# A change to a kernel

A Trainium2 kernel in raw Bass. Each change is traced through the code before it is run; then its result is given, and at the end why.

## The inputs

The reference program's inputs, by name, type and shape:

~~~text
x: float32 [8, 256, 128]
ctx_1024: float32 [8, 256, 128]
mask_BxS2_ik0: int32 [8, 256]
mask_BxSxS2_fk1: float32 [8, 256, 256]
L0_attn_Wq: float32 [128, 128]
L0_attn_Wk: float32 [128, 128]
L0_attn_Wv: float32 [128, 128]
L0_attn_Wo: float32 [128, 128]
L0_xattn_Wq: float32 [128, 128]
L0_xattn_bq: float32 [128]
L0_xattn_Wk: float32 [128, 128]
L0_xattn_bk: float32 [128]
L0_xattn_Wv: float32 [128, 128]
L0_xattn_bv: float32 [128]
L0_xattn_Wo: float32 [128, 128]
L0_xattn_bo: float32 [128]
L0_ffn_w_gate: float32 [512, 128]
L0_ffn_w_up: float32 [512, 128]
L0_ffn_w_down: float32 [128, 512]
L1_attn_norm_w: float32 [4, 128]
L1_attn_norm_b: float32 [4, 128]
L1_attn_in_proj_w: float32 [4, 128, 512]
L1_attn_conv_w: float32 [4, 256, 4]
L1_attn_conv_b: float32 [4, 256]
L1_attn_xproj_w: float32 [4, 256, 96]
L1_attn_dtproj_w: float32 [4, 64, 256]
L1_attn_dtproj_b: float32 [4, 256]
L1_attn_A_log: float32 [4, 256, 16]
L1_attn_skip_D: float32 [4, 256]
L1_attn_out_proj_w: float32 [4, 256, 128]
L1_attn_fn_w: float32 [128]
L1_attn_fn_b: float32 [128]
L1_xattn_w_q: float32 [16, 128, 64]
L1_xattn_w_k: float32 [16, 128, 64]
L1_xattn_w_v: float32 [16, 128, 64]
L1_xattn_w_o: float32 [16, 64, 128]
L1_ffn_router_w: float32 [8, 128]
L1_ffn_router_b: float32 [8]
L1_ffn_expert_w: float32 [8, 128, 128]
L1_ffn_expert_b: float32 [8, 128]
~~~

## The kernel

This version passes the check below. Parts that the changes do not touch are left out, as marked.

~~~python
from contextlib import ExitStack
import concourse.bass as bass
from concourse import mybir
ALU = mybir.AluOpType
ACT = mybir.ActivationFunctionType
AX = mybir.AxisListType
F32 = mybir.dt.float32
BF16 = mybir.dt.bfloat16
I32 = mybir.dt.int32
ds = bass.ds
P = 128
B = 8
# ... lines 13 to 15 left out
CH = 512
# ... lines 17 to 20 left out
F = 512
DI = 256
NS = 16
RANK = 64
TAPS = 4
NBLK = 4
NE = 8
# ... lines 28 to 33 left out
    def sb(self, name, shape, dt=F32):
        return self.ctx.enter_context(self.nc.sbuf_tensor(name, shape, dt))
# ... lines 36 to 46 left out
    def sb(self, name, shape, dt=F32):
        return self.ctx.enter_context(self.nc.sbuf_tensor(f"{self.name}_{name}", shape, dt))
# ... lines 49 to 52 left out
def constants(c):
    nc = c.nc
    c.ident = c.sb("ident", [P, P])
# ... lines 56 to 61 left out
    with Stage(c, "const") as s:
        made = s.sem("made")
        with nc.Block() as block:
            @block.gpsimd
            def _(pool):
# ... lines 67 to 81 left out
class Norm:
# ... lines 83 to 86 left out
    def on_tensor(self, pe, finish=True):
        c, base = self.c, self.base
        centred, squared, var_done, _, _, _, done = c.norm_sems
# ... lines 90 to 97 left out
    def on_scalar(self, act):
        c, base = self.c, self.base
        centred, squared, var_done, lnv_done, rstd_done, _, _ = c.norm_sems
# ... lines 101 to 104 left out
        for h in range(4):
# ... lines 106 to 108 left out
            act.activation(self.rstd[:, h * CH:(h + 1) * CH], self.lnv[:, h * CH:(h + 1) * CH], ACT.Exp,
                           scale=-0.5).then_inc(rstd_done, 1)
    def on_vector(self, dve):
        c, base = self.c, self.base
        _, _, _, _, rstd_done, _, done = c.norm_sems
# ... lines 114 to 118 left out
class TwoNorms:
# ... lines 120 to 123 left out
    def centre(self, pe, n, h):
        c = self.c
        centred, done = c.norm_sems[0], c.norm_sems[6]
# ... lines 127 to 140 left out
    def inv_std(self, act, n, h):
        c = self.c
        var_done, lnv_done, rstd_done = c.norm_sems[2:5]
# ... lines 144 to 152 left out
    def add(self, dve, h, biased):
        c = self.c
        rstd_done, scaled, done = c.norm_sems[4:7]
# ... lines 156 to 162 left out
    def scale(self, dve, h):
        c = self.c
        rstd_done, done = c.norm_sems[4], c.norm_sems[6]
# ... lines 166 to 169 left out
def norm_stage(c, name, src, dst, cleared=()):
    nc = c.nc
    with Stage(c, name) as s:
# ... lines 173 to 175 left out
        centred, squared, var_done, lnv_done, rstd_done, scaled, done = c.norm_sems
        base = 4 * c.norms
        c.norms += 1
        with nc.Block() as block:
            @block.gpsimd
            def _(pool):
# ... lines 182 to 184 left out
            def _(pe):
# ... lines 186 to 193 left out
            def _(act):
# ... lines 195 to 198 left out
                for h in range(4):
# ... lines 200 to 203 left out
                    act.activation(rstd[:, h * CH:(h + 1) * CH], lnv[:, h * CH:(h + 1) * CH], ACT.Exp,
                                   scale=-0.5).then_inc(rstd_done, 1)
            @block.vector
            def _(dve):
# ... lines 208 to 211 left out
def opening_stage(c, g):
# ... lines 213 to 218 left out
    with Stage(c, "la") as s:
# ... lines 220 to 254 left out
        centred, squared, var_done, lnv_done, rstd_done, _, normed = c.norm_sems
# ... lines 256 to 269 left out
        with nc.Block() as block:
            @block.sync
            def _(sp):
# ... lines 273 to 282 left out
            def _(pool):
# ... lines 284 to 322 left out
            def _(pe):
# ... lines 324 to 409 left out
                def weigh(b, g):
# ... lines 411 to 417 left out
                    for kt in range(2):
                        for i in range(4):
                            n = g * GRP + 2 * (i % 2) + i // 2
                            mm = pe.matmul(c.ps[32 * i:32 * i + 32, PV, kt * P:L],
# ... lines 422 to 424 left out
                                           skip_group_check=True)
# ... lines 426 to 459 left out
            def _(act):
# ... lines 461 to 520 left out
            def _(dve):
# ... lines 522 to 641 left out
def cross_attention_stage(c, name, D, masked_rows, weights, prefetch=None):
# ... lines 643 to 646 left out
    QB = max(1, OG // 2)
# ... lines 648 to 652 left out
    NO = 1 if small else 4
    RP, RT = 8, 8
    LAG = 4
    FIRST_UNIT = NH // 2
    SCALE = float(D) ** -0.5
# ... lines 658 to 668 left out
    with Stage(c, name) as s:
# ... lines 670 to 717 left out
        def groups(n, b, p, first):
            done = n - LAG
# ... lines 720 to 731 left out
        with nc.Block() as block:
            if masked_rows:
                @block.sync
                def _(sp):
# ... lines 736 to 742 left out
            def _(pool):
# ... lines 744 to 763 left out
            def _(pe):
# ... lines 765 to 777 left out
                def project(b, n, first, second):
                    bank = c.ps[:, projection_bank(n), :]
# ... lines 780 to 907 left out
            def _(act):
# ... lines 909 to 924 left out
                def evacuate(b, p, n, first, second):
                    act.wait_ge(proj, b * NP + n + 1)
                    bank = c.ps[:, projection_bank(n), :]
                    if n < NQK:
                        scale = SCALE if n < QB else 1.0
# ... lines 930 to 936 left out
                        else:
                            gr = 2 * (n % QB)
                            act.activation((q if n < QB else k)[:, p, gr:gr + 2, :].rearrange("p j l -> p (j l)"), bank,
                                           ACT.Copy, scale=scale).then_inc(evac, 1)
                        return
                    act.activation(v[:, p, :, :, :].rearrange("p t i (a c) -> p (t i) a c", c=40)[:, :, :, 0:D],
                                   bank[:, 0:L].rearrange("p (i a d) -> p i a d", a=4, d=D),
                                   ACT.Copy).then_inc(evac, 1)
                if small:
                    act.activation(cb[:, :], c.cT[:, 0:L], ACT.Copy).then_inc(ctx_in, 1)
                    act.wait_ge(consts, 4)
                def keys_of_pair(b, p, n):
                    a = head(n)
                    act.activation(km[:, p, n // 2, :], k[:, p, :], ACT.Copy, scale=member[:, a:a + 1]).then_inc(km_done, 1)
# ... lines 951 to 964 left out
                def body(b, p, fresh, first, last):
                    for n in range(NH):
# ... lines 967 to 987 left out
                        if small and n == 4 and not last:
                            act.wait_ge(proj, b * NP + NP)
                            act.activation(cb[:, :], c.cT[:, ds(b * L + L, L)], ACT.Copy).then_inc(ctx_in, 1)
# ... lines 991 to 994 left out
            def _(dve):
# ... lines 996 to 1002 left out
                def maximum(b, p, n, first):
                    dve.wait_ge(scores, b * NH + n + 1)
                    bank = c.ps[:, score_bank(p, n), :].rearrange("p (t k) -> p t k", t=2)
                    if n >= 2 or not first:
                        dve.wait_ge(exp_done, b * NH + n - 1)
                    if not small:
                        dve.tensor_tensor(sm[:, n % 2, :, :], bank, m[:, ds(b * 2, 2), :], ALU.mult).then_inc(s_free, 1)
# ... lines 1010 to 1021 left out
                def output_bank(b, u, first):
                    dve.wait_ge(pv, b * NG + (u + 1) * NG // NO)
# ... lines 1024 to 1071 left out
def ffn_stage(c, g):
# ... lines 1073 to 1076 left out
    with Stage(c, "ffn") as s:
# ... lines 1078 to 1085 left out
        gate = s.sb("gate", [P, 2, F])
# ... lines 1087 to 1092 left out
        (turned, top_done, unit_done, xr_done, xq_done, xq_turned, xqT_done, gu, gate_done, hid_done, ht_top, ht_unit,
         ht_inv, ht_out, hr_done, hr_turned, hqT_done, down, y_done, y_turned, x_done, less_set) = (s.sem(n) for n in (
# ... lines 1095 to 1100 left out
        with nc.Block() as block:
            @block.sync
            def _(sp):
                c.weights.load(sp, g, 0)
            @block.gpsimd
            def _(pool):
# ... lines 1107 to 1110 left out
            def _(pe):
# ... lines 1112 to 1140 left out
                def down_projection(j):
                    if j >= 1:
                        pe.wait_ge(y_done, 2 * j)
# ... lines 1144 to 1149 left out
                def turn_output(j):
                    if j >= 1:
                        pe.wait_ge(x_done, j)
                    for t in (2 * j, 2 * j + 1):
                        pe.wait_ge(y_done, t + 1)
# ... lines 1155 to 1174 left out
            def _(act):
                norm.on_scalar(act)
                def tokens(a):
                    act.wait_ge(xq_turned, a + 1)
                    act.activation(xqT[:, a * CH:(a + 1) * CH], c.psb(4 + a)[:, 0:CH], ACT.Copy).then_inc(xqT_done, 1)
                def gates(t):
# ... lines 1181 to 1183 left out
                    act.activation(gate[:, t % 2, :], c.ps[:, 2 * (t % 2), :], ACT.Silu, scale=s_gate[:, t:t + 1]).then_inc(gate_done, 1)
# ... lines 1185 to 1190 left out
                def outputs(j):
# ... lines 1192 to 1195 left out
                    for t in range(2):
                        act.activation(y[:, t, :], c.ps[:, DOWN, t * P:(t + 1) * P], ACT.Copy,
                                       scale=ht[:, j % 2, 3, t:t + 1]).then_inc(y_done, 1)
# ... lines 1199 to 1218 left out
            def _(dve):
                norm.on_vector(dve)
                dve.memset(less[:, :], -ROUND).then_inc(less_set, 1)
                def quantise(half):
# ... lines 1223 to 1235 left out
                    for a in chunks:
                        tiles = slice(a * TB, (a + 1) * TB)
                        dve.tensor_tensor(xr[:, tiles, :], c.ps[:, a, :].rearrange("p (t d) -> p t d", t=TB),
                                          inv[:, tiles].unsqueeze(2).broadcast_to([P, TB, P]), ALU.mult).then_inc(xr_done, 1)
# ... lines 1240 to 1249 left out
                for j in range(NPAIR):
                    b = j % 2
                    for t in (2 * j, 2 * j + 1):
# ... lines 1253 to 1256 left out
                        dve.scalar_tensor_tensor(out=hid[:, t % 2, :], in0=c.ps[:, 2 * (t % 2) + 1, :], scalar=s_up[:, t:t + 1],
                                                 in1=gate[:, t % 2, :], op0=ALU.mult, op1=ALU.mult).then_inc(hid_done, 1)
# ... lines 1259 to 1268 left out
                    if j >= 2:
                        dve.wait_ge(y_done, 2 * j - 2)
# ... lines 1271 to 1279 left out
class RecurrentWeights:
    LOADS = 21 * 16
    def __init__(self, c):
# ... lines 1283 to 1293 left out
        self.weights_in, self.tap_w, self.dd_done = (
            c.whole.enter_context(c.nc.semaphore(f"ma_{n}")) for n in ("weights_in", "tap_w", "dd_done"))
    def load(self, sp, g, i):
        b, xb, gq, e32 = i % 2, RANK + 2 * NS, 4, 32
        done = self.weights_in
        if i >= 1:
            sp.wait_ge(self.tap_w, 3 * i)
            sp.wait_ge(done, self.LOADS * i)
        sp.dma_start(self.w_in[:, :], g["m_in"][i]).then_inc(done, 16)
        sp.dma_start(self.cwb[:, :, :], g["m_cw"][i].rearrange("(a c) t -> a c t", a=1).broadcast_to([P, DI, TAPS])).then_inc(done, 16)
        sp.dma_start(self.vec[:, b, 2:3], g["m_nw"][i].rearrange("(p a) -> p a", a=1)).then_inc(done, 16)
        sp.dma_start(self.vec[:, b, 3:4], g["m_nb"][i].rearrange("(p a) -> p a", a=1)).then_inc(done, 16)
        sp.dma_start(self.vec[:, b, 0:2], g["m_cb"][i].rearrange("(h p) -> p h", p=P),
                     allow_slow_non_contiguous=True).then_inc(done, 16)
        sp.dma_start(self.w_x[:, b, :, :], g["m_xw"][i].rearrange("(h p) n -> p h n", p=P)).then_inc(done, 16)
        sp.dma_start(self.w_dt[0:RANK, b, :], g["m_dw"][i]).then_inc(done, 16)
        sp.dma_start(self.w_dt[xb:xb + 1, b, :], g["m_db"][i].rearrange("(a n) -> a n", a=1)).then_inc(done, 16)
        for h in range(2):
            for q in range(gq):
                sp.dma_start(self.A[:, b, h, q, :],
                             g["m_al"][i].rearrange("(h e q) (n o) -> h q e n o", h=2, q=gq, o=4)[h, q]).then_inc(done, 16)
        sp.dma_start(self.vec[:, b, 4:6], g["m_D"][i].rearrange("(h p) -> p h", p=P),
                     allow_slow_non_contiguous=True).then_inc(done, 16)
        for q in range(gq):
            sp.dma_start(self.w_out[q * e32:(q + 1) * e32, b, :, :],
                         g["m_ow"][i].rearrange("(h e q) n -> q e h n", h=2, q=gq)[q]).then_inc(done, 16)
# ... lines 1320 to 1325 left out
    def prepare_taps(self, pool, i):
        b = i % 2
        pool.tensor_tensor(self.w_tap[:, b, :, :], self.w_in[:, 0:DI].unsqueeze(1).broadcast_to([P, TAPS, DI]),
                           self.cwb[:, :, :].rearrange("p c t -> p t c"), ALU.mult).then_inc(self.tap_w, 1)
    def prepare_skip(self, pool, c, i):
        b, gq = i % 2, 4
        for h in range(2):
            pool.tensor_scalar(self.dD[:, b, h, :].rearrange("p (q e) -> p q e", q=gq),
                               c.ident[:, :].rearrange("p (e q) -> p q e", q=gq),
                               self.vec[:, b, 4 + h:5 + h], None, ALU.mult).then_inc(self.dd_done, 1)
def mamba_stage(c, g):
    nc = c.nc
    XB = RANK + 2 * NS
    QUARTERS = 4
    NF = NBLK * QUARTERS
    ITEMS = 16
    NK = NF * ITEMS
# ... lines 1343 to 1351 stand in the diff
    def by_tensor(k):
        return k % ITEMS in TURNED
    def n_times_b(k):
        return k - n_turned(k)
    def n_turned(k):
        return sum(by_tensor(a) for a in range(k))
    def n_vector(k):
        return sum(on_vector(a) for a in range(k))
# ... lines 1360 to 1367 stand in the diff
        weights_in, tap_w, dd_done = w.weights_in, w.tap_w, w.dd_done
        fold = s.sb("fold", [P, E32])
        sq = s.sb("sq", [P, CH])
        rstd = s.sb("rstd", [P, CH])
        hn = s.sb("hn", [P, CH])
        u = s.sb("u", [P, 2, 2, CH])
        z = s.sb("z", [P, 3, 2, CH])
        xp = s.sb("xp", [XB + 1, CH])
        dt = s.sb("dt", [P, 2, CH])
# ... lines 1377 to 1386 stand in the diff
        kv = s.sb("kv", [P, 2, CH])
        bc_d = nc.dram_tensor("ma_bc_d", [2, 2 * NS, CH], F32, kind="Internal").ap()
        dt_d = nc.dram_tensor("ma_dt_d", [2, 2, P, CH], F32, kind="Internal").ap()
        dtu_d = nc.dram_tensor("ma_dtu_d", [2, 2, P, CH], F32, kind="Internal").ap()
        names = ("consts a_exp a_done centred squared var_done lnv_done rstd_done scaled "
                 "hn_done u_ps u_done z_ps z_done x_ps xp_done dt_ps abs_done exp_done ln_done dt_done dtu_done first_set "
                 "bc_out bt_in ct_in dt_out0 dt_out1 dt_in0 dt_in1 dtu_in0 dtu_in1 da_done dbu_done scan_done "
                 "c_vector c_pool y_done gated out_ps resid kv_w_in kv_ps kv_done kv_out0 kv_out1 "
                 "bT_ps bT_done dtuT_ps dtuT_done rows_done turned").split()
        (consts, a_exp, a_done, centred, squared, var_done, lnv_done, rstd_done, scaled,
         hn_done, u_ps, u_done, z_ps, z_done, x_ps, xp_done, dt_ps, abs_done, exp_done, ln_done, dt_done, dtu_done, first_set,
         bc_out, bt_in, ct_in, dt_out0, dt_out1, dt_in0, dt_in1, dtu_in0, dtu_in1, da_done, dbu_done, scan_done,
         c_vector, c_pool, y_done, gated, out_ps, resid, kv_w_in, kv_ps, kv_done, kv_out0, kv_out1,
         bT_ps, bT_done, dtuT_ps, dtuT_done, rows_done, turned) = (s.sem(n) for n in names)
        kv_out = (kv_out0, kv_out1)
        dt_out, dt_in, dtu_in = (dt_out0, dt_out1), (dt_in0, dt_in1), (dtu_in0, dtu_in1)
# ... lines 1403 to 1409 stand in the diff
        def kv_store(sp, j):
            sp.wait_ge(kv_done, j + 1)
            src = kv[:, j % 2, :]
            if j < KV_K:
                gr, q = divmod(j, 4)
                dst = c.keys_d[2 * q:2 * q + 2, :, gr, :].rearrange("b p l -> p b l")
                src = by_seq(src)
            else:
                half, t = divmod(j - KV_K, 16)
                dst = c.values_d[t, :, half * CH:(half + 1) * CH]
            sp.dma_start(dst, src).then_inc(kv_out[j % 2], 16)
        def cols(f):
            q = f % QUARTERS
            return slice(q * CH, (q + 1) * CH)
        def by_seq(ap):
            return ap.rearrange("p (b l) -> p b l", l=L)
        def pair(k):
            a = 2 * (k % 2)
            return c.ps[:, a:a + 2, :].rearrange("p a l -> p (a l)")
# ... lines 1429 to 1436 stand in the diff
            else:
                eng.wait_ge(c_pool, n_pool(k) + 1)
        def wait_batch(eng, k0):
            eng.wait_ge(c_vector, n_vector(k0 + 4))
            eng.wait_ge(c_pool, n_pool(k0 + 4))
        with nc.Block() as block:
            @block.sync
            def _(sp):
                kv_weight(sp, 0)
                for f in range(-1, NF):
# ... lines 1447 to 1450 left out
                    if F == NF:
                        for a in range(4):
                            kv_store(sp, 4 * f + a)
                        break
                    if f >= 0 and f % QUARTERS == 1 and f // QUARTERS + 1 < NBLK:
                        i = f // QUARTERS + 1
# ... lines 1457 to 1474 stand in the diff
                        sp.dma_start(dt_d[d, h], dt[:, h, :]).then_inc(dt_out[h], 16)
                    def spread(dst, src, h, done):
                        sp.dma_start(dst[:, h, :, :].rearrange("p q t -> p (q t)"),
                                     src[d, h].rearrange("(e a q) t -> e a (q t)", a=1, q=GQ)
# ... lines 1479 to 1497 stand in the diff
            @block.gpsimd
            def _(pool):
                pool.memset(fold[:, :], 1.0).then_inc(consts, 1)
                pool.wait_ge(consts, 1)
                pool.memset(w_dt[RANK:XB, :, :], 0.0).then_inc(consts, 1)
# ... lines 1503 to 1505 left out
                pool.affine_select(out=fold[:, :], in_=fold[:, :], compare_op=ALU.is_ge, fill=0.0,
                                   base=0, pattern=[[-NI, E32]], channel_multiplier=1).then_inc(consts, 1)
                pool.wait_ge(consts, 4)
                pool.affine_select(out=fold[:, :], in_=fold[:, :], compare_op=ALU.is_ge, fill=0.0,
                                   base=NI - 1, pattern=[[NI, E32]], channel_multiplier=-1).then_inc(consts, 1)
                def rates(i):
# ... lines 1512 to 1526 stand in the diff
                    if k % ITEMS == 0:
                        pool.wait_ge(ct_in, 16 * (k // ITEMS + 1))
                    pool.tensor_tensor(hs[:, k % SLOTS, :, :], hs[:, k % SLOTS, :, :], rows(Ct, k), ALU.mult).then_inc(c_pool, 1)
                def dt_times_u(F):
                    for h in range(2):
                        pool.wait_ge(dt_done, 2 * F + h + 1)
                        pool.tensor_tensor(dtu[:, h, :], dt[:, h, :], u[:, F % 2, h, :], ALU.mult).then_inc(first_set, 1)
# ... lines 1534 to 1539 left out
                for f in range(NF):
                    i = f // QUARTERS + 1
                    for t in range(ITEMS):
                        k = f * ITEMS + t
# ... lines 1544 to 1547 left out
                        if t == 8 and f + 1 < NF:
                            dt_times_u(f + 1)
                        if f % QUARTERS == 1 and i < NBLK:
# ... lines 1551 to 1554 left out
                        if f % QUARTERS == 2 and i < NBLK and t == 14:
# ... lines 1556 to 1558 left out
            def _(pe):
                def tap_projection(F, h, bank):
                    b = (F // QUARTERS) % 2
                    pe.wait_ge(tap_w, 3 * (F // QUARTERS) + 3)
                    pe.wait_ge(hn_done, F + 1)
                    for e in range(TAPS):
                        out, src = c.ps[:, bank, :], hn[:, :]
                        if e:
                            out, src = by_seq(out)[:, :, e:L], by_seq(src)[:, :, 0:L - e]
                        mm = pe.matmul(out, w_tap[:, b, TAPS - 1 - e, h * P:(h + 1) * P], src,
                                       start=(e == 0), stop=(e == TAPS - 1), skip_group_check=True)
                    mm.then_inc(u_ps, 1)
                def gate_projection(F, h, bank):
                    b = (F // QUARTERS) % 2
                    pe.matmul(c.ps[:, bank, :], w_gate[:, b, h, :], hn[:, :], start=True, stop=True).then_inc(z_ps, 1)
                def x_projection(F):
                    b = (F // QUARTERS) % 2
                    pe.wait_ge(u_done, 2 * F + 2)
                    for h in range(2):
                        mm = pe.matmul(c.ps[0:XB, PB, :], w_x[:, b, h, :], u[:, F % 2, h, :], start=(h == 0), stop=(h == 1))
                    mm.then_inc(x_ps, 1)
                def dt_projection(F):
                    b = (F // QUARTERS) % 2
                    pe.wait_ge(xp_done, F + 1)
                    pe.wait_ge(z_done, 2 * F + 2)
                    for h, bank in ((0, PA), (1, PB)):
                        pe.matmul(c.ps[:, bank, :], w_dt[:, b, h * P:(h + 1) * P], xp[:, :], start=True, stop=True
                                  ).then_inc(dt_ps, 1)
                def skip(f, h):
# ... lines 1588 to 1600 stand in the diff
                    pe.wait_ge(gated, 2 * f + 2)
                    for h in range(2):
                        pe.matmul(c.ps[:, PA, :], w_out[:, b, h, :], z[:, f % 3, h, :], start=(h == 0), stop=False)
                    pe.matmul(c.ps[:, PA, :], c.ident[:, :], xm[:, cols(f)], start=False, stop=True).then_inc(out_ps, 1)
                def kv_job(j, bank):
                    if j % 16 == 0:
                        pe.wait_ge(kv_w_in, 16 * (j // 16 + 1))
                    if j < KV_K:
                        gr, q = divmod(j, 4)
                        at = (gr % 4) * P
                        pe.matmul(c.ps[:, bank, :], w_kv[:, at:at + P], c.cT[:, q * CH:(q + 1) * CH],
                                  start=True, stop=True).then_inc(kv_ps, 1)
                    else:
                        t = (j - KV_K) % 16
                        pe.matmul(c.ps[:, bank, :], c.cT[:, t * P:(t + 1) * P], w_kv[:, :],
                                  start=True, stop=True).then_inc(kv_ps, 1)
                def centre(G):
                    if G >= QUARTERS:
                        pe.wait_ge(resid, G - QUARTERS + 1)
                    pe.matmul(c.ps[:, PB, :], c.centre[:, :], xm[:, cols(G)], start=True, stop=True).then_inc(centred, 1)
                def average(G):
                    pe.wait_ge(squared, G + 1)
                    pe.matmul(c.ps[:, PA, :], c.average[:, :], sq[:, :], start=True, stop=True).then_inc(var_done, 1)
                def turn_b(F):
                    for a in range(4):
                        mm = pe.transpose(c.ps[:, PA, a * 2 * NS:(a + 1) * 2 * NS], xp[RANK:XB, a * P:(a + 1) * P],
                                          c.ident[RANK:XB, RANK:XB])
# ... lines 1628 to 1641 stand in the diff
                        pe.wait_ge(scan_done, k - 1)
# ... lines 1643 to 1649 stand in the diff
                pe.wait_ge(consts, 5)
# ... lines 1651 to 1691 stand in the diff
                    if G < NF:
                        centre(G)
                    if F < NF:
                        pe.wait_ge(bT_done, F + 1)
                    if f >= 1:
                        if f >= NF - 1:
# ... lines 1698 to 1726 stand in the diff
                    if by_tensor(k):
                        act.wait_ge(y_done, (k - SLOTS) // 4 + 1)
                    elif k >= 2:
                        if on_vector(k - 2):
                            act.wait_ge(c_vector, n_vector(k - 2) + 1)
# ... lines 1732 to 1738 stand in the diff
                def kv_copy(j, bank):
                    act.wait_ge(kv_ps, j + 1)
                    if j >= 2:
                        act.wait_ge(kv_out[j % 2], 16 * (j // 2))
                    act.activation(kv[:, j % 2, :], c.ps[:, bank, :], ACT.Copy).then_inc(kv_done, 1)
# ... lines 1744 to 1766 stand in the diff
                def inv_std(G):
                    act.wait_ge(var_done, G + 1)
                    act.activation(rstd[:, :], c.ps[:, PA, :], ACT.Ln, bias=c.eps[:, 0:1]).then_inc(lnv_done, 1)
                    act.wait_ge(lnv_done, G + 1)
                    act.activation(rstd[:, :], rstd[:, :], ACT.Exp, scale=-0.5).then_inc(rstd_done, 1)
                def affine(G):
                    b = (G // QUARTERS) % 2
                    act.wait_ge(weights_in, LOADS * (G // QUARTERS + 1))
                    act.wait_ge(scaled, G + 1)
                    act.activation(hn[:, :], sq[:, :], ACT.Identity, scale=vec[:, b, 2:3], bias=vec[:, b, 3:4]).then_inc(hn_done, 1)
                def silus(F):
                    b = (F // QUARTERS) % 2
                    act.preload_act_table_set("silu_and_others")
                    for h, bank in ((0, PA), (1, PB)):
                        act.wait_ge(u_ps, 2 * F + h + 1)
                        act.activation(u[:, F % 2, h, :], c.ps[:, bank, :], ACT.Silu, bias=vec[:, b, h:h + 1]).then_inc(u_done, 1)
                    for h, bank in ((0, Y[1]), (1, PA)):
                        act.wait_ge(z_ps, 2 * F + h + 1)
                        act.activation(z[:, F % 3, h, :], c.ps[:, bank, :], ACT.Silu).then_inc(z_done, 1)
                    act.preload_act_table_set("natural_log_exp_and_others")
                def x_rows(F):
# ... lines 1788 to 1790 left out
                    act.activation(xp[0:XB, :], c.ps[0:XB, PB, :], ACT.Copy).then_inc(xp_done, 1)
                def residual(f):
                    act.wait_ge(out_ps, f + 1)
                    act.activation(xm[:, cols(f)], c.ps[:, PA, :], ACT.Copy).then_inc(resid, 1)
                def magnitude(F):
# ... lines 1796 to 1798 left out
                    for h, bank in ((0, PA), (1, PB)):
# ... lines 1800 to 1802 left out
                def exponential(F):
                    act.wait_ge(abs_done, F + 1)
                    act.activation(dtu[:, :, :], dtu[:, :, :], ACT.Exp, scale=-1.0).then_inc(exp_done, 1)
                def logarithm(F):
                    act.wait_ge(exp_done, F + 1)
                    act.activation(dtu[:, :, :], dtu[:, :, :], ACT.Ln, bias=c.one[:, 0:1]).then_inc(ln_done, 1)
# ... lines 1809 to 1827 left out
                for i in range(SCALED[ITEMS - 1]):
                    scale_rows(0, i)
                for f in range(NF):
                    F, G = f + 1, f + 2
                    for t in range(ITEMS):
                        k = f * ITEMS + t
                        if k + 1 < NK:
                            decay(k + 1)
                        if F < NF:
# ... lines 1837 to 1846 left out
                        if G < NF:
# ... lines 1848 to 1850 left out
                            residual(f - 1)
                        if G < NF:
                            if t == 12:
                                inv_std(G)
                            if t == 14:
# ... lines 1856 to 1862 stand in the diff
                            for i in range(early if F < NF else 0):
                                scale_rows(F, i)
                        else:
                            made = early + sum(SCALED[:t])
# ... lines 1867 to 1873 stand in the diff
            @block.vector
            def _(dve):
                def scaled_x(G):
                    dve.wait_ge(rstd_done, G + 1)
                    dve.tensor_tensor(sq[:, :], c.ps[:, PB, :], rstd[:, :], ALU.mult).then_inc(scaled, 1)
                def step_size(F):
                    if F >= 1:
                        dve.wait_ge(dt_out0, 32 * F)
                        dve.wait_ge(dt_out1, 32 * F)
                    dve.wait_ge(ln_done, F + 1)
                    for h, bank in ((0, PA), (1, PB)):
# ... lines 1885 to 1891 stand in the diff
                    if by_tensor(k):
                        dve.wait_ge(turned, n_turned(k) + 1)
                    else:
                        dve.wait_ge(dbu_done, n_times_b(k) + 1)
                    dve.wait_ge(da_done, k + 1)
# ... lines 1897 to 1899 left out
                def times_c(k):
                    dve.wait_ge(scan_done, k + 1)
                    if k % ITEMS == min(NORM_D):
                        dve.wait_ge(ct_in, 16 * (k // ITEMS + 1))
                    dve.tensor_tensor(hs[:, k % SLOTS, :, :], c.ps[:, 2 * (k % 2):2 * (k % 2) + 2, :], rows(Ct, k),
# ... lines 1905 to 1908 left out
                for f in range(NF + 1):
                    F, G = f + 1, f + 2
                    if f == NF:
                        gate(f - 1, 1)
                        break
                    for t in range(ITEMS):
                        k = f * ITEMS + t
                        scan(k)
                        if on_vector(k):
                            times_c(k)
                        if t == 1 and f >= 1:
# ... lines 1920 to 1929 stand in the diff
    NTH = NT // 2
    with Stage(c, "moe") as s:
        pr = s.sb("pr", [P, NT, NE])
        st = s.sb("st", [P, 3, NT])
        more = s.sb("more", [P, NT, NE, NE])
        same = s.sb("same", [P, NT, NE, NE])
        before = s.sb("before", [P, NE, NE])
# ... lines 1937 to 1950 left out
        NI = 2 * NE
        norm = Norm(c, *(s.sb(n, [P, T]) for n in ("sq", "lnv", "rstd")))
        lnv_done, normed, base = c.norm_sems[3], c.norm_sems[6], norm.base
# ... lines 1954 to 1956 left out
        with nc.Block() as block:
            @block.gpsimd
            def _(pool):
# ... lines 1960 to 1971 left out
            def _(sp):
# ... lines 1973 to 1977 left out
            def _(pe):
# ... lines 1979 to 1993 left out
                def biases(h):
# ... lines 1995 to 1997 left out
                    for a in range(2):
                        for k in range(3):
                            pe.matmul(c.ps[:, 4 + 2 * h + a, :], ebp[:, k, :],
                                      pTb[:, h * HALF + a * CH:h * HALF + (a + 1) * CH], start=(k == 0), stop=False,
                                      skip_group_check=True)
# ... lines 2003 to 2016 left out
                for n in range(NI + 1):
# ... lines 2018 to 2029 left out
                    if n >= 1:
# ... lines 2031 to 2034 left out
                        for a in range(2):
                            mm = pe.matmul(c.ps[:, 4 + 2 * h + a, :], ewT[:, e, :],
                                           xe[:, (n - 1) % 2, a * CH:(a + 1) * CH], start=False, stop=(e == NE - 1),
                                           skip_group_check=True)
# ... lines 2039 to 2051 left out
            def _(act):
                norm.on_scalar(act)
                act.activation(ebp[:, 0, :], c.eb[:, :], ACT.Copy).then_inc(part_1, 1)
                act.wait_ge(left, 1)
                act.activation(ebp[:, 1, :], ebr[:, :], ACT.Copy).then_inc(part_2, 1)
# ... lines 2057 to 2060 left out
                for a in range(2):
                    act.wait_ge(we_turned, a + 1)
                    act.activation(ewT[:, 4 * a:4 * a + 4, :].rearrange("p e d -> p (e d)"), c.ps[:, 6 + a, :],
                                   ACT.Copy).then_inc(ewT_done, 1)
                for h in range(2):
                    act.wait_ge(turned, h + 1)
                    act.activation(pTb[:, h * HALF:(h + 1) * HALF], c.ps[0:NE, 4 + 2 * h:6 + 2 * h, :].rearrange("p a l -> p (a l)"),
                                   ACT.Copy).then_inc(pT_done, 1)
                for n in range(3):
                    act.wait_ge(x_turned, n + 1)
                    act.activation(o[:, 4 * n:4 * n + 4, :], c.ps[:, 4 + n % 2, :].rearrange("p (k d) -> p k d", k=4),
                                   ACT.Copy).then_inc(copied[n], 1)
            @block.vector
            def _(dve):
# ... lines 2075 to 2077 left out
                def scores(h):
# ... lines 2079 to 2081 left out
                    dve.tensor_tensor(pr[:, tt, :], lg, c.rb[:, :].unsqueeze(1).broadcast_to([P, NTH, NE]), ALU.add).then_inc(step[h], 1)
# ... lines 2083 to 2094 left out
                def ranking(h, part):
# ... lines 2096 to 2103 left out
                    if part == 2:
                        dve.wait_ge(consts, 4)
                        flat = same[:, tt, :, :].rearrange("p t e j -> p t (e j)")
                        dve.tensor_tensor(flat, flat, before[:, :, :].rearrange("p e j -> p (e j)").unsqueeze(1)
                                          .broadcast_to([P, NTH, NE * NE]), ALU.mult).then_inc(step[h], 1)
# ... lines 2109 to 2141 left out
def decoder_kernel(nc, g):
    with ExitStack() as ctx:
        c = Chip(nc, ctx)
        c.ps = ctx.enter_context(nc.psum_tensor("ps", [P, 8, CH], F32))
# ... lines 2146 to 2148 left out
        c.norm_sems = [ctx.enter_context(nc.semaphore(f"norm_{n}")) for n in ("centred", "squared", "var_done", "lnv_done", "rstd_done",
# ... lines 2150 to 2235 left out
~~~

## The check

Each version is built for the chip and then run in the instruction-level simulator with its race detector on. The run must end, and the outputs must be finite and agree with the reference within bounds. A version can fail by a data race, a semaphore race, a deadlock, NaN or inf, wrong values, a read of memory that it has not written, or a refusal by the build. The simulator fills memory that was never written with NaN and refuses most reads of bytes that still belong to an earlier tile.

## Change 1, to the kernel above

~~~diff
--- before.py
+++ after.py
@@ -1343,9 +1343,13 @@
     GQ, NI, NO, E32 = 4, 4, 4, 32
     SLOTS, AHEAD = 8, 3
     BIG = 1.0e24
-    NORM_D = set(range(16)) - {0, 5, 9, 10, 11, 12, 13}
-    TURNED = {12, 13, 14, 15}
-    SCALED = (3, 4, 0, 1, 2, 3, 3, 3, 3, 4, 3, 0, 0, 0, 0, 3)
+    NORM_D = set(range(16)) - {0, 6, 8, 9, 12, 13, 14}
+    TURNED = {10, 11, 14, 15}
+    SCALED = (2, 2, 0, 3, 2, 1, 0, 1, 2, 0, 0, 0, 0, 0, 0, 3)
+    FIRST, LAST_B, LAST = (0, 6), (5, 13), (11, 15)
+    ORDER = tuple((0, no, qp) for no in range(3) for qp in range(2)) + ((1, 0, 0), (1, 0, 1), (1, 1, 0), (1, 1, 1),
+                                                                        (0, 3, 0), (0, 3, 1), (1, 2, 0), (1, 2, 1),
+                                                                        (1, 3, 0), (1, 3, 1))
     xm = c.xn
     def on_vector(k):
         return k % ITEMS in NORM_D
@@ -1360,8 +1364,7 @@
     def n_pool(k):
         return k - n_vector(k)
     def place(k):
-        s = k % ITEMS
-        return k // ITEMS, s // 8, (s // 4) % 2, s % 4
+        return (k // ITEMS,) + ORDER[k % ITEMS]
     with Stage(c, "ma") as s:
         w = c.weights
         w_gate, w_tap, w_x, w_dt, w_out, dD, A, vec = w.w_gate, w.w_tap, w.w_x, w.w_dt, w.w_out, w.dD, w.A, w.vec
@@ -1377,10 +1380,10 @@
         dtu = s.sb("dtu", [P, 2, CH])
         dtR = s.sb("dtR", [P, 2, GQ, CH])
         dtuR = s.sb("dtuR", [P, 2, GQ, CH])
-        dtuT = s.sb("dtuT", [P, 4, P])
-        BT = s.sb("BT", [P, 2, 4, 2, NI])
+        dtuT = s.sb("dtuT", [P, 2, 4, P])
+        BT = s.sb("BT", [P, 2, 4, NI])
         rowB = s.sb("rowB", [P, 4, 2, GQ, E32, NI])
-        Bt = s.sb("Bt", [P, 2, NO, CH])
+        Bt = s.sb("Bt", [P, 2, NO - 1, CH])
         Ct = s.sb("Ct", [P, 2, NO, CH])
         hs = s.sb("hs", [P, SLOTS, 2, CH])
         w_kv = s.sb("w_kv", [P, CH])
@@ -1403,7 +1406,8 @@
         LOADS = w.LOADS
         PA, PB, Y = 6, 7, (4, 5)
         KV_K = 32
-        KV_AT = (4, 7, 12, 14)
+        KV_AT = (0, 1, 4, 6)
+        KV_BANK = (Y[0], Y[0], Y[1], Y[1])
         def kv_weight(sp, i):
             src = g["x1k" if i < 2 else "x1v"].rearrange("n e d -> e n d")[:, 8 * (i % 2):8 * (i % 2) + 8, :]
             sp.dma_start(w_kv[:, :].rearrange("e (n d) -> e n d", d=64), src).then_inc(kv_w_in, 16)
@@ -1429,8 +1433,8 @@
         def slot(k):
             return hs[:, k % SLOTS, :, :].rearrange("p a l -> p (a l)")
         def rows(tile, k):
-            f, _, np_, _ = place(k)
-            return tile[:, f % 2, 2 * np_:2 * np_ + 2, :]
+            f, _, no, _ = place(k)
+            return tile[:, f % 2, no, :].unsqueeze(1).broadcast_to([P, 2, CH])
         def wait_item(eng, k):
             if on_vector(k):
                 eng.wait_ge(c_vector, n_vector(k) + 1)
@@ -1457,18 +1461,19 @@
                         if i >= 2:
                             sp.wait_ge(resid, QUARTERS * (i - 1))
                         w.load(sp, g, i)
+                    if f >= 0:
+                        kv_store(sp, 4 * f)
+                        kv_store(sp, 4 * f + 1)
                     sp.wait_ge(xp_done, F + 1)
                     sp.dma_start(bc_d[d], xp[RANK:XB, :]).then_inc(bc_out, 16)
                     if F >= 2:
                         wait_batch(sp, ITEMS * (F - 1) - 4)
                     sp.wait_ge(bc_out, 16 * (F + 1))
                     for k, (dst, done) in enumerate(((Bt, bt_in), (Ct, ct_in))):
+                        used = (NO - 1 + k) * CH
                         sp.dma_start(dst[:, d, :, :].rearrange("p o t -> p (o t)"),
                                      bc_d[d, k * NS:(k + 1) * NS, :].rearrange("(a n o) t -> a n (o t)", a=1, o=NO)
-                                     .broadcast_to([E32, NI, NO * CH])).then_inc(done, 16)
-                    if f >= 0:
-                        kv_store(sp, 4 * f)
-                        kv_store(sp, 4 * f + 1)
+                                     [:, :, 0:used].broadcast_to([E32, NI, used])).then_inc(done, 16)
                     for h in range(2):
                         sp.wait_ge(dtu_done, 2 * F + h + 1)
                         sp.dma_start(dtu_d[d, h], dtu[:, h, :]).then_inc(dt_out[h], 16)
@@ -1479,19 +1484,19 @@
                                      .broadcast_to([E32, NI, GQ * CH])).then_inc(done, 16)
                     sp.wait_ge(dt_out[0], 32 * (F + 1))
                     if f >= 0:
-                        sp.wait_ge(dbu_done, n_times_b(f * ITEMS + 8))
+                        sp.wait_ge(dbu_done, n_times_b(f * ITEMS + LAST_B[0] + 1))
                     spread(dtuR, dtu_d, 0, dtu_in[0])
                     if f >= 0:
-                        sp.wait_ge(da_done, f * ITEMS + 8)
+                        sp.wait_ge(da_done, f * ITEMS + LAST[0] + 1)
                     spread(dtR, dt_d, 0, dt_in[0])
                     sp.wait_ge(dt_out[1], 32 * (F + 1))
                     if f >= 0:
-                        sp.wait_ge(dbu_done, n_times_b(f * ITEMS + 16))
+                        sp.wait_ge(dbu_done, n_times_b(f * ITEMS + LAST_B[1] + 1))
                     spread(dtuR, dtu_d, 1, dtu_in[1])
                     if f >= 0:
                         kv_store(sp, 4 * f + 2)
                         kv_store(sp, 4 * f + 3)
-                        sp.wait_ge(da_done, f * ITEMS + 16)
+                        sp.wait_ge(da_done, f * ITEMS + LAST[1] + 1)
                     spread(dtR, dt_d, 1, dt_in[1])
                 for done in kv_out:
                     sp.wait_ge(done, 32 * 16)
@@ -1512,15 +1517,15 @@
                     pool.wait_ge(a_exp, i + 1)
                     pool.tensor_scalar(A[:, i % 2, :, :, :], A[:, i % 2, :, :, :], -1.0, -1.0e-20, ALU.mult, ALU.min).then_inc(a_done, 1)
                 def times_b(k):
-                    f, h, np_, q = place(k)
+                    f, h, _, qp = place(k)
                     if k % ITEMS == 0:
                         pool.wait_ge(bt_in, 16 * (f + 1))
-                    if k % 8 == 0:
+                    if k % ITEMS == FIRST[h]:
                         pool.wait_ge(dtu_in[h], 16 * (f + 1))
                     if k >= SLOTS and k % 4 == 0:
                         pool.wait_ge(y_done, (k - SLOTS) // 4 + 1)
                     pool.tensor_tensor(hs[:, k % SLOTS, :, :],
-                                       dtuR[:, h, q, :].unsqueeze(1).broadcast_to([P, 2, CH]),
+                                       dtuR[:, h, 2 * qp:2 * qp + 2, :],
                                        rows(Bt, k), ALU.mult).then_inc(dbu_done, 1)
                 def times_c(k):
                     pool.wait_ge(scan_done, k + 1)
@@ -1588,13 +1593,14 @@
                     b = (f // QUARTERS) % 2
                     pe.matmul(c.ps[:, Y[h], :], dD[:, b, h, :], u[:, f % 2, h, :], start=True, stop=False, skip_group_check=True)
                 def sum_y(f, j):
-                    h = j // 2
                     k0 = f * ITEMS + 4 * j
                     wait_batch(pe, k0)
-                    for a in range(2):
-                        for q in range(GQ):
-                            mm = pe.matmul(c.ps[q * E32:(q + 1) * E32, Y[h], :], fold[:, :], hs[:, (k0 + q) % SLOTS, a, :],
-                                           start=False, stop=(j % 2 == 1 and a == 1), skip_group_check=True)
+                    for k in range(k0, k0 + 4):
+                        _, h, _, qp = place(k)
+                        for a in range(2):
+                            q = 2 * qp + a
+                            mm = pe.matmul(c.ps[q * E32:(q + 1) * E32, Y[h], :], fold[:, :], hs[:, k % SLOTS, a, :],
+                                           start=False, stop=(k % ITEMS in (LAST[h] - 1, LAST[h])), skip_group_check=True)
                     mm.then_inc(y_done, 1)
                 def out_projection(f):
                     b = (f // QUARTERS) % 2
@@ -1628,14 +1634,16 @@
                     mm.then_inc(bT_ps, 1)
                 def turn_dtu(F):
                     if F + 1 < NF:
+                        pe.wait_ge(lnv_done, F + 2)
                         pe.wait_ge(scaled, F + 2)
                     pe.wait_ge(dtu_done, 2 * F + 2)
-                    for a in range(4):
-                        mm = pe.transpose(c.ps[:, PB, a * P:(a + 1) * P], dtu[:, 1, a * P:(a + 1) * P], c.ident[:, :])
+                    for h, bank in ((0, PA), (1, PB)):
+                        for a in range(4):
+                            mm = pe.transpose(c.ps[:, bank, a * P:(a + 1) * P], dtu[:, h, a * P:(a + 1) * P], c.ident[:, :])
                     mm.then_inc(dtuT_ps, 1)
                 def turn_rows(k):
-                    f, h, np_, q = place(k)
-                    pe.wait_ge(rows_done, 32 * (f + 1))
+                    f, h, _, qp = place(k)
+                    pe.wait_ge(rows_done, 16 * (f + 1))
                     if on_vector(k - 2):
                         pe.wait_ge(c_vector, n_vector(k - 2) + 1)
                     else:
@@ -1643,7 +1651,7 @@
                     for a in range(2):
                         for t in range(4):
                             mm = pe.transpose(c.ps[:, 2 * (k % 2) + a, t * P:(t + 1) * P],
-                                              rowB[:, t, a, q, :, :].rearrange("p e n -> p (e n)"), c.ident[:, :])
+                                              rowB[:, t, h, 2 * qp + a, :, :].rearrange("p e n -> p (e n)"), c.ident[:, :])
                     mm.then_inc(turned, 1)
                 centre(0)
                 average(0)
@@ -1651,41 +1659,45 @@
                 for f in range(-1, NF + 1):
                     F, G = f + 1, f + 2
                     if F < NF:
-                        tap_projection(F, 0, PA)
-                    if F < NF:
                         if f >= 0:
                             pe.wait_ge(dtuT_done, f + 1)
-                        tap_projection(F, 1, PB)
+                        tap_projection(F, 0, PA)
                     if f >= 1:
                         sum_y(f - 1, 3)
                     if 0 <= f < NF:
-                        pe.wait_ge(dd_done, 2 * (f // QUARTERS) + 2)
                         if f >= 1:
                             pe.wait_ge(gated, 2 * f - 1)
-                            pe.wait_ge(kv_done, 4 * f)
-                        skip(f, 0)
+                        kv_job(4 * f, Y[0])
                     if F < NF:
+                        tap_projection(F, 1, PB)
                         if f >= 1:
                             pe.wait_ge(gated, 2 * f)
                         gate_projection(F, 0, Y[1])
+                    if 0 <= f < NF:
+                        pe.wait_ge(kv_done, 4 * f + 1)
+                        kv_job(4 * f + 1, Y[0])
+                    if F < NF:
                         pe.wait_ge(u_done, 2 * F + 1)
                         gate_projection(F, 1, PA)
                         x_projection(F)
                     if 0 <= f < NF:
+                        pe.wait_ge(dd_done, 2 * (f // QUARTERS) + 2)
+                        pe.wait_ge(kv_done, 4 * f + 2)
+                        skip(f, 0)
                         if F < NF:
                             pe.wait_ge(z_done, 2 * F + 1)
                         else:
                             pe.wait_ge(gated, 2 * f)
-                        kv_job(4 * f, Y[1])
+                        kv_job(4 * f + 2, Y[1])
                         sum_y(f, 0)
                     if F < NF:
                         dt_projection(F)
                     if 0 <= f < NF:
-                        pe.wait_ge(kv_done, 4 * f + 1)
-                        kv_job(4 * f + 1, Y[1])
+                        pe.wait_ge(kv_done, 4 * f + 3)
+                        kv_job(4 * f + 3, Y[1])
+                        pe.wait_ge(kv_done, 4 * f + 4)
+                        skip(f, 1)
                         sum_y(f, 1)
-                        pe.wait_ge(kv_done, 4 * f + 2)
-                        skip(f, 1)
                     if F < NF:
                         pe.wait_ge(dt_done, 2 * F + 2)
                         turn_b(F)
@@ -1698,29 +1710,24 @@
                             pe.wait_ge(resid, f - 1)
                         out_projection(f - 1)
                     if 0 <= f < NF:
-                        pe.wait_ge(gated, 2 * f + 1)
-                        kv_job(4 * f + 2, Y[0])
-                    if 0 <= f < NF:
-                        turn_rows(f * ITEMS + 12)
+                        turn_rows(f * ITEMS + 10)
                     if G < NF:
                         if f >= 1:
                             pe.wait_ge(resid, f)
                         average(G)
                     if 0 <= f < NF:
-                        turn_rows(f * ITEMS + 13)
+                        turn_rows(f * ITEMS + 11)
                         sum_y(f, 2)
                         turn_rows(f * ITEMS + 14)
-                        pe.wait_ge(kv_done, 4 * f + 3)
-                        kv_job(4 * f + 3, Y[0])
+                    if F < NF:
+                        turn_dtu(F)
                     if 0 <= f < NF:
                         turn_rows(f * ITEMS + 15)
-                    if F < NF:
-                        turn_dtu(F)
             @block.scalar
             def _(act):
                 def decay(k):
-                    f, h, np_, q = place(k)
-                    if k % 8 == 0:
+                    f, h, no, qp = place(k)
+                    if k % ITEMS == FIRST[h]:
                         act.wait_ge(dt_in[h], 16 * (f + 1))
                     if k % (ITEMS * QUARTERS) == 0:
                         act.wait_ge(a_done, f // QUARTERS + 1)
@@ -1732,7 +1739,7 @@
                         else:
                             act.wait_ge(scan_done, k - 1)
                     for a in range(2):
-                        no = 2 * np_ + a
+                        q = 2 * qp + a
                         e = act.activation(hs[:, k % SLOTS, a, :] if by_tensor(k) else c.ps[:, 2 * (k % 2) + a, :], dtR[:, h, q, :], ACT.Exp,
                                            scale=A[:, (f // QUARTERS) % 2, h, q, no:no + 1])
                     e.then_inc(da_done, 1)
@@ -1744,23 +1751,24 @@
                 def copy_b(F):
                     act.wait_ge(bT_ps, F + 1)
                     if F >= 2:
-                        act.wait_ge(rows_done, 32 * (F - 1))
-                    act.activation(BT[:, F % 2, :, :, :], c.ps[:, PA, 0:4 * 2 * NS].rearrange("p (t x n o) -> p t x o n", t=4, x=2, o=NO)
-                                   [:, :, 0, 2:4, :], ACT.Copy).then_inc(bT_done, 1)
+                        act.wait_ge(rows_done, 16 * (F - 1))
+                    act.activation(BT[:, F % 2, :, :], c.ps[:, PA, 0:4 * 2 * NS].rearrange("p (t x n o) -> p t x o n", t=4, x=2, o=NO)
+                                   [:, :, 0, NO - 1, :], ACT.Copy).then_inc(bT_done, 1)
                 def copy_dtu(F):
                     act.wait_ge(dtuT_ps, F + 1)
                     if F >= 1:
-                        act.wait_ge(rows_done, 32 * F)
-                    act.activation(dtuT[:, :, :].rearrange("p t e -> p (t e)"), c.ps[:, PB, :], ACT.Copy).then_inc(dtuT_done, 1)
+                        act.wait_ge(rows_done, 16 * F)
+                    act.activation(dtuT[:, :, :, :].rearrange("p h t e -> p h (t e)"), c.ps[:, PA:PB + 1, :], ACT.Copy
+                                   ).then_inc(dtuT_done, 1)
                 def scale_rows(f, i):
                     if i == 0:
                         act.wait_ge(bT_done, f + 1)
                         act.wait_ge(dtuT_done, f + 1)
                         if f >= 1:
                             act.wait_ge(turned, 4 * f)
-                    t, a, ni = i // 8, i // 4 % 2, i % 4
-                    act.activation(rowB[:, t, a, :, :, ni], dtuT[:, t, :].rearrange("p (e q) -> p q e", q=GQ), ACT.Copy,
-                                   scale=BT[:, f % 2, t, a, ni:ni + 1]).then_inc(rows_done, 1)
+                    t, ni = divmod(i, 4)
+                    act.activation(rowB[:, t, :, :, :, ni], dtuT[:, :, t, :].rearrange("p h (e q) -> p h q e", q=GQ), ACT.Copy,
+                                   scale=BT[:, f % 2, t, ni:ni + 1]).then_inc(rows_done, 1)
                 def square(G):
                     act.wait_ge(centred, G + 1)
                     act.activation(sq[:, :], c.ps[:, PB, :], ACT.Square).then_inc(squared, 1)
@@ -1856,7 +1864,7 @@
                                 affine(G)
                         if F < NF and t == 9:
                             copy_b(F)
-                        if F < NF and t == 15:
+                        if F < NF and t == 14:
                             copy_dtu(F)
                         early = SCALED[ITEMS - 1]
                         if t == ITEMS - 1:
@@ -1867,7 +1875,7 @@
                             for i in range(made, made + SCALED[t]):
                                 scale_rows(f, i)
                         if t in KV_AT:
-                            kv_copy(4 * f + KV_AT.index(t), Y[1] if t < 9 else Y[0])
+                            kv_copy(4 * f + KV_AT.index(t), KV_BANK[KV_AT.index(t)])
                         if t == 14 and f % QUARTERS == 1 and f // QUARTERS + 1 < NBLK:
                             rates(f // QUARTERS + 1)
                 residual(NF - 1)
@@ -1885,7 +1893,7 @@
                         dve.scalar_tensor_tensor(out=dt[:, h, :], in0=c.ps[:, bank, :], scalar=0.0, in1=dtu[:, h, :],
                                                  op0=ALU.max, op1=ALU.add).then_inc(dt_done, 1)
                 def gate(f, h):
-                    dve.wait_ge(y_done, 4 * f + 2 * h + 2)
+                    dve.wait_ge(y_done, 4 * f + h + 3)
                     zz = z[:, f % 3, h, :]
                     dve.tensor_tensor(zz, c.ps[:, Y[h], :], zz, ALU.mult).then_inc(gated, 1)
                 def scan(k):
@@ -1920,10 +1928,10 @@
                             gate(f - 1, 1)
                         if t == 8 and F < NF:
                             step_size(F)
-                        if t == 9:
-                            gate(f, 0)
                         if t == 13 and G < NF:
                             scaled_x(G)
+                        if t == 14:
+                            gate(f, 0)
 def expert_stage(c, g):
     nc = c.nc
     xn = c.xn
~~~

### Trace

1. The hunks in diff order.
- NORM_D, TURNED, SCALED, FIRST, LAST_B, LAST, ORDER: which items go to which engine, and in what order.
- `place`: returns (f, h, no, qp).
- dtuT gains a half dimension. BT keeps only state row 3. Bt has 3 rows.
- KV_AT and KV_BANK: copy times and banks 4, 4, 5, 5.
- `rows`: one row, broadcast over two groups.
- sync queue: two kv stores move up, Bt load shortened, dbu_done and da_done thresholds changed.
- pool `times_b`: operands and FIRST wait.
- PE: `sum_y`, `turn_dtu` (now banks PA=6 and PB=7), `turn_rows`, main order.
- ACT: `decay`, `copy_b`, `copy_dtu` (t=14), `scale_rows`.
- DVE: `gate(f,0)` at t=14, y_done threshold.

2. ORDER by hand. Items 0-5 are h=0, no 0-2. Items 6-9 are h=1, no 0-1. Items 10, 11 are h=0, no 3. Items 12, 13 are h=1, no 2. Items 14, 15 are h=1, no 3. All 16 (h,no,qp) occur once. TURNED {10,11,14,15} is exactly no=3, so `rows(Bt, k)` in `times_b` asks for no 0 to 2 only, provided the left-out pool call skips turned items. Bt's three rows suffice. Ct keeps four.

3. Loads. `used` is 1536 for Bt and 2048 for Ct, and the destinations hold the same lengths. Rewriting dtuR[0] waits for n_times_b(16f+6), items 0-5. dtuR[1] waits for n_times_b(16f+14), twelve products. dtR[0] waits for 12 decays, dtR[1] for 16. Each is the last user of its half. FIRST=(0,6) puts the input waits at the first h=0 and h=1 items.

4. Slots of hs. `times_b` waits when k%4==0. Items 0, 4, 8, 12 are all pool products, so 13 is covered by 12. Turned items 10, 11 wait y_done for (10-8)//4+1=1, and 14, 15 for 2, inside `decay`. These cover items 2, 3 and 6, 7. PSUM pair k%2 is guarded against item k-2 in `decay` or `turn_rows`. Closed.

5. rows_done. SCALED[15]=3 early, then 2+2+0+3+2+1+0+1+2=13, total 16, as `turn_rows` expects. BT[F%2] was last used by F-2, ended at 16(F-1). dtuT is rewritten after 16F. rowB is rewritten after `turned` reaches 4F. `divmod(i, 4)` covers four t and four ni. Input and output of `scale_rows` are both [P,2,4,32]; `copy_dtu` is [P,2,512] on both sides. These are legal ScalarE PSUM reads and SBUF writes.

6. Sums. `sum_y(f,1)` takes items 4, 5 into Y[0] and 6, 7 into Y[1]. `skip(f,1)` now precedes it, so the start=True matmul opens bank 5 first. `sum_y(f,2)` takes 8, 9 into Y[1] and 10, 11 into Y[0]. Y[0] is thus complete at y_done 4f+3 and Y[1] at 4f+4, matching `4 * f + h + 3`. Decay uses q=2qp+a with A[...,no], and the output partitions use the same q.

7. kv jobs: can they deadlock? Job 4f in bank 4 follows gated 2f-1. Its copy is at t=0. Job 4f+1 waits kv_done 4f+1; its copy is at t=1. PE first needs gated 2f, from DVE t=1, whose decay(1) was issued at ACT t=0. Copy 4f+2 (t=4) needs store 4f, now ahead of the xp_done wait. Copy 4f+3 (t=6) needs store 4f+1, likewise. `silus` stands at a left-out t; at t=1 to 4 nothing closes a cycle.

8. End-of-trip order. PE does turn_rows(14), turn_dtu(F), turn_rows(15). turn_dtu needs `scaled`, from DVE t=13, which needs items up to 13 only. copy_dtu at ACT t=14 waits on that. DVE scan(15) needs turn_rows(15), after it. ACT t=15 waits turned 4F. No cycle. `gate(f,0)` needs sum_y(f,2), earlier on PE.

9. Bank PA in `turn_dtu`, new. In a middle trip PA holds out_projection(f-1), then average(G) after `pe.wait_ge(resid, f)`, and `pe.wait_ge(lnv_done, F + 2)` covers the Ln read. For f=-1, lnv_done 2 covers average(1). copy_dtu is followed by `dtuT_done` before tap_projection(F,0,PA). Closed for G<NF.

10. The trip f=NF-2=14: F=15, G=16. centre and average are skipped, and with them `pe.wait_ge(resid, f)`. `F + 1 < NF` is 16<16, false, so turn_dtu(15) waits only dtu_done 32. PE wrote PA in out_projection(13); ACT's `residual(13)` reads it. Which wait puts that read before the transposes? The `resid` wait under `f >= NF - 1` comes in trip 15, too late.

11. Indirect order for step 10. sum_y(14,2) needs item 11, so decay(11), issued at ACT t=10. turn_rows(14) has k-2=12 on pool, so it waits scan_done through item 12, hence decay(12), issued first at ACT t=11. dtu_done comes from work near t=8. The ScalarE queue is strict FIFO per the Trainium skill's PSUM page, so a residual at t=10 or earlier would be covered. One at t=11 stands after decay(12) and is not covered. The line that gives t is left out. The neighbours are copy_b at 9 and inv_std at 12, with square and residual between, so 10 or 11 are the candidates. The old turn_dtu wrote only PB and had no such exposure.

12. After it, trip 15: out_projection(14) overwrites PA after copy_dtu(15). kv_done 61 follows that copy on ACT, so this closes.

13. Weighing. Indices, counts, shapes and most waits agree. The one access without a printed ordering line is turn_dtu(15) writing bank 6 against residual(13)'s read. No printed `resid` wait precedes it, and indirect order reaches only decay(12). The forecast is a data race on PA, uncertain because residual's t is unseen; otherwise the version passes.

Verdict before the run: it fails with a data race (chance of passing: 50 in 100).

### Result

The version failed with a data race.

~~~text
PsumBankConflict: PSUM bank conflict (core 0): PE WRITE(ps) and the earlier Activation READ(ps) both use PSUM bank 6, partitions 0-31, and nothing orders them: the earlier instruction is Activation instruction #1655 and engine PE is only synchronized with Activation instructions through #1654.
Prior Instruction I-11850 : ACT Activation wait:S[ma_out_ps]>=14 out=[dt.float32@xn_set+512:[[2048, 128], [1, 512]]] in=[dt.float32@ps_set+3072:[[4096, 128], [1, 512]], 0, 1, 0] func=ActivationFunctionType.Copy  update:S[ma_resid]++1
Current Instruction I-9877 :  PE Matmult wait:S[ma_dtu_done]>=32 out=[dt.float32@ps_set+3072:[[4096, 128], [1, 128]]] in=[dt.float32@ident_set:[[128, 128], [1, 128]], dt.float32@ma_dtu_set:[[1024, 128], [1, 128]]] start_tensor_calc=True stop_tensor_calc=True is_transpose=True tile_size=(128, 128) tile_position=(0, 0) 
~~~

## Trying a fix

Step 10 found it. `out_ps` >= 14 with `xn_set+512` is `residual(13)`, Activation #1655; `dtu_done` >= 32 is `turn_dtu(15)`; offset 3072 is bank 6, PA. PE is synchronized only through #1654. The last `turn_dtu` needs `resid` >= 14, which is F - 1.

~~~diff
--- before.py
+++ after.py
@@ -1637,4 +1637,6 @@
                         pe.wait_ge(lnv_done, F + 2)
                         pe.wait_ge(scaled, F + 2)
+                    else:
+                        pe.wait_ge(resid, F - 1)
                     pe.wait_ge(dtu_done, 2 * F + 2)
                     for h, bank in ((0, PA), (1, PB)):
~~~

The new wait for `resid` >= 14 puts the read in `residual(13)` before the transposes into PA. It closes no cycle: `out_projection(13)` stands earlier on PE, and `residual(13)` stands before `copy_dtu(15)` on ScalarE. Earlier trips already have `pe.wait_ge(resid, f)`. The remaining risk is a second fault in the last trip, whose printed waits on `kv_done`, `gated` and `resid` appear sufficient. Chance of passing: 87 in 100.

The patched version passed the check.

The pass confirms that `pe.wait_ge(resid, F - 1)` orders the last `turn_dtu` after the residual's read; the patched version was not run on a chip. It cures the fault and adds no wait in other trips. It holds the transposes only until that read is done, which the rule on one bank asks for anyway. "Earlier trips already have" the `resid` wait holds from f = 1. That `residual(13)` precedes `copy_dtu(15)` rests partly on a left-out t.

## Why change 1 failed

The deciding rule is from the Trainium skill's PSUM page: accesses by two engines to one bank and quadrant must be kept apart by a semaphore, since the hardware does not arbitrate. Before the change `turn_dtu` wrote only PB, so its last call, in the trip f = 14, needed no order against a reader of PA.

A chip would be exposed too: overlap raises `PSUM_COLLISION` and can corrupt the read, and an early transpose would put dtu data into `xm`. Not run on a chip.

The trace in hindsight. Steps 10 and 11 decided it and hold. The last sentence of step 5 is loose: only `copy_dtu` reads PSUM there, while `scale_rows` reads `dtuT`, which is in SBUF. Step 11 leaned on left-out lines: the residual's t was unseen ("10 or 11 are the candidates"), and "dtu_done comes from work near t=8" rests on the printed `if t == 8 and f + 1 < NF` before `dt_times_u(f + 1)`, while the line that raises `dtu_done` is not printed. In step 13, "No printed `resid` wait precedes it" is too wide: earlier trips wait on `resid`, but only up to 13, and none of those waits reaches the 14 that `residual(13)` raises. The message settles the open doubt about the order: PE stops one Activation instruction short of the residual. That fits a residual right after `decay(12)` at t = 11, which is likely, though the trip position is not printed. The pass of the patched version also supports the closings in steps 3 to 9 and 12 as far as the simulator checks them.

To carry over. When a change makes an engine write a further PSUM bank in a pipelined loop, list that bank's last reader in the final trips too, where guards such as `if G < NF` drop a stage together with the wait that ordered the reader.
